# Input LayerNorm source, row-max storage in the masked cross-attention softmax, and the hand-offs of the input tile in a hand-synchronised decoder block

A Trainium2 kernel in raw Bass, reviewed for correctness before it was run.

## The reference

~~~python
import numpy as np
import jax
import jax.numpy as jnp
def _softmax(x, axis=-1):
    return jax.nn.softmax(x, axis=axis)
def _gelu(x):
    return jax.nn.gelu(x, approximate=True)
def _silu(x):
    return jax.nn.silu(x)
def _sigmoid(x):
    return jax.nn.sigmoid(x)
def _layernorm(x, axis=-1, eps=1e-05):
    m = jnp.mean(x, axis=axis, keepdims=True)
    v = jnp.var(x, axis=axis, keepdims=True)
    return (x - m) / jnp.sqrt(v + eps)
def _scatter_add(tgt, idx, src, axis=0):
    return tgt.at[idx].add(src)
def _segment_sum(src, seg, n):
    return jax.ops.segment_sum(src, seg, n)
kernel_name = 'mk_decoder_preln_d1_seqx_r8_fc74ea'
def setup_inputs(seed: int=0):
    np.random.seed(seed)
    _w = jnp.asarray
    def _rec_inputs():
        import jax
        import jax.numpy as jnp
        _rk = jax.random.key(seed)
        x = 7.22e-05 + 1 * jax.random.normal(jax.random.fold_in(_rk, 1), (128, 64, 128), jnp.float32)
        _lenS = 64 - jax.random.randint(jax.random.fold_in(_rk, 7), (128,), 0, max(1, 64 // 4) + 1, jnp.int32)
        _lenS2 = 64 - jax.random.randint(jax.random.fold_in(_rk, 8), (128,), 0, max(1, 64 // 4) + 1, jnp.int32)
        _ctx_1024P = jax.random.normal(jax.random.fold_in(_rk, 11), (128, 16, 128), jnp.float32)
        _ctx_1024c = jax.random.dirichlet(jax.random.fold_in(_rk, 511), 0.3 * jnp.ones((16,), jnp.float32), (128, 64))
        _ctx_1024t = jnp.einsum('bsk,bkd->bsd', _ctx_1024c, _ctx_1024P)
        _ctx_1024t = _ctx_1024t * jax.lax.rsqrt(jnp.mean(jnp.square(_ctx_1024t)) + 1e-12) * 0.953939
        ctx_1024 = 4.13588e-05 + 0.999923 * (_ctx_1024t + 0.3 * jax.random.normal(jax.random.fold_in(_rk, 611), (128, 64, 128), jnp.float32))
        return (x, ctx_1024)
    x, ctx_1024 = _rec_inputs()
    def _L0_attn_setup():
        import jax, jax.numpy as jnp
        import numpy as np
        DIM = 128
        NUM_HEADS = 16
        DIM_HEAD = 64
        POOL = 8
        SCALE = DIM_HEAD ** (-0.5)
        key = jax.random.key(seed)
        k1, k2, k3, k4 = jax.random.split(key, 4)
        inner = NUM_HEADS * DIM_HEAD
        x = jax.random.normal(k1, (4, 512, DIM), dtype=jnp.float32)
        Wqkv = jax.random.normal(k2, (DIM, 3 * inner), dtype=jnp.float32) * DIM ** (-0.5)
        Wo = jax.random.normal(k3, (inner, DIM), dtype=jnp.float32) * inner ** (-0.5)
        bo = jax.random.normal(k4, (DIM,), dtype=jnp.float32) * 0.01
        return {'x': x, 'Wqkv': Wqkv, 'Wo': Wo, 'bo': bo}
    _L0_attn_all = _L0_attn_setup()
    _L0_attn_in = {k: v for k, v in _L0_attn_all.items() if k in ('Wqkv', 'Wo', 'bo')}
    del _L0_attn_all
    def _L0_xattn_setup():
        import jax, jax.numpy as jnp
        import numpy as np
        N_HEADS = 16
        D_MODEL = 128
        D_K = D_MODEL // N_HEADS
        NEG_INF = -1000000000.0
        def _split_heads(x):
            B, S, _ = x.shape
            return x.reshape(B, S, N_HEADS, D_K).transpose(0, 2, 1, 3)
        key = jax.random.key(seed)
        ks = jax.random.split(key, 7)
        B, S, D = (4, 256, D_MODEL)
        scale = 1.0 / np.sqrt(D)
        return {'query': jax.random.normal(ks[0], (B, S, D), dtype=jnp.float32), 'key': jax.random.normal(ks[1], (B, S, D), dtype=jnp.float32), 'value': jax.random.normal(ks[2], (B, S, D), dtype=jnp.float32), 'Wq': jax.random.normal(ks[3], (D, D), dtype=jnp.float32) * scale, 'Wk': jax.random.normal(ks[4], (D, D), dtype=jnp.float32) * scale, 'Wv': jax.random.normal(ks[5], (D, D), dtype=jnp.float32) * scale, 'Wo': jax.random.normal(ks[6], (D, D), dtype=jnp.float32) * scale}
    _L0_xattn_all = _L0_xattn_setup()
    _L0_xattn_in = {k: v for k, v in _L0_xattn_all.items() if k in ('Wq', 'Wk', 'Wv', 'Wo')}
    del _L0_xattn_all
    def _L0_ffn_setup():
        import jax, jax.numpy as jnp
        import numpy as np
        DIM = 128
        E = 16
        TOPK = 2
        G = 4
        TOPK_G = 2
        INTER = 64
        N_SHARED = 2
        ROUTE_SCALE = 1.0
        def _gate(xf, gate_w, gate_b):
            scores = xf @ gate_w.T
            scores = jax.nn.softmax(scores.astype(jnp.float32), axis=-1)
            orig = scores
            scores = scores + gate_b
            T = xf.shape[0]
            sg = scores.reshape(T, G, E // G)
            group_scores = jax.lax.top_k(sg, 2)[0].sum(-1)
            _, gidx = jax.lax.top_k(group_scores, TOPK_G)
            keep = jax.nn.one_hot(gidx, G).sum(axis=1) > 0
            sg = jnp.where(keep[:, :, None], sg, -jnp.inf)
            scores = sg.reshape(T, E)
            _, idx = jax.lax.top_k(scores, TOPK)
            weights = jnp.take_along_axis(orig, idx, axis=1)
            weights = (weights * ROUTE_SCALE).astype(xf.dtype)
            return (weights, idx)
        key = jax.random.key(seed)
        ks = jax.random.split(key, 16)
        s = lambda fan_in: 1.0 / np.sqrt(fan_in)
        inp = {'x': jax.random.normal(ks[0], (4, 128, DIM), dtype=jnp.float32), 'gate_w': jax.random.normal(ks[1], (E, DIM), dtype=jnp.float32) * s(DIM), 'gate_b': jnp.zeros((E,), dtype=jnp.float32), 'We1': jax.random.normal(ks[2], (E, DIM, INTER), dtype=jnp.float32) * s(DIM), 'be1': jnp.zeros((E, INTER), dtype=jnp.float32), 'We2': jax.random.normal(ks[3], (E, INTER, DIM), dtype=jnp.float32) * s(INTER), 'be2': jnp.zeros((E, DIM), dtype=jnp.float32), 'We3': jax.random.normal(ks[4], (E, DIM, INTER), dtype=jnp.float32) * s(DIM), 'be3': jnp.zeros((E, INTER), dtype=jnp.float32), 'ws1': jax.random.normal(ks[5], (DIM, N_SHARED * INTER), dtype=jnp.float32) * s(DIM), 'bs1': jnp.zeros((N_SHARED * INTER,), dtype=jnp.float32), 'ws2': jax.random.normal(ks[6], (N_SHARED * INTER, DIM), dtype=jnp.float32) * s(N_SHARED * INTER), 'bs2': jnp.zeros((DIM,), dtype=jnp.float32), 'ws3': jax.random.normal(ks[7], (DIM, N_SHARED * INTER), dtype=jnp.float32) * s(DIM), 'bs3': jnp.zeros((N_SHARED * INTER,), dtype=jnp.float32)}
        return inp
    _L0_ffn_all = _L0_ffn_setup()
    _L0_ffn_in = {k: v for k, v in _L0_ffn_all.items() if k in ('gate_w', 'gate_b', 'We1', 'be1', 'We2', 'be2', 'We3', 'be3', 'ws1', 'bs1', 'ws2', 'bs2', 'ws3', 'bs3')}
    del _L0_ffn_all
    return {'x': x, 'ctx_1024': ctx_1024, 'L0_attn_Wqkv': _L0_attn_in['Wqkv'], 'L0_attn_Wo': _L0_attn_in['Wo'], 'L0_attn_bo': _L0_attn_in['bo'], 'L0_xattn_Wq': _L0_xattn_in['Wq'], 'L0_xattn_Wk': _L0_xattn_in['Wk'], 'L0_xattn_Wv': _L0_xattn_in['Wv'], 'L0_xattn_Wo': _L0_xattn_in['Wo'], 'L0_ffn_gate_w': _L0_ffn_in['gate_w'], 'L0_ffn_gate_b': _L0_ffn_in['gate_b'], 'L0_ffn_We1': _L0_ffn_in['We1'], 'L0_ffn_be1': _L0_ffn_in['be1'], 'L0_ffn_We2': _L0_ffn_in['We2'], 'L0_ffn_be2': _L0_ffn_in['be2'], 'L0_ffn_We3': _L0_ffn_in['We3'], 'L0_ffn_be3': _L0_ffn_in['be3'], 'L0_ffn_ws1': _L0_ffn_in['ws1'], 'L0_ffn_bs1': _L0_ffn_in['bs1'], 'L0_ffn_ws2': _L0_ffn_in['ws2'], 'L0_ffn_bs2': _L0_ffn_in['bs2'], 'L0_ffn_ws3': _L0_ffn_in['ws3'], 'L0_ffn_bs3': _L0_ffn_in['bs3']}
def reference(x, ctx_1024, L0_attn_Wqkv, L0_attn_Wo, L0_attn_bo, L0_xattn_Wq, L0_xattn_Wk, L0_xattn_Wv, L0_xattn_Wo, L0_ffn_gate_w, L0_ffn_gate_b, L0_ffn_We1, L0_ffn_be1, L0_ffn_We2, L0_ffn_be2, L0_ffn_We3, L0_ffn_be3, L0_ffn_ws1, L0_ffn_bs1, L0_ffn_ws2, L0_ffn_bs2, L0_ffn_ws3, L0_ffn_bs3):
    import jax
    import jax.numpy as jnp
    def _L0_attn_ref(x, Wqkv, Wo, bo):
        import jax, jax.numpy as jnp
        import numpy as np
        DIM = 128
        NUM_HEADS = 16
        DIM_HEAD = 64
        POOL = 8
        SCALE = DIM_HEAD ** (-0.5)
        b, t, _ = x.shape
        h, d = (NUM_HEADS, DIM_HEAD)
        qkv = x @ Wqkv
        qkv = qkv.reshape(b, t, 3, h, d)
        qkv = jnp.transpose(qkv, (2, 0, 3, 1, 4))
        q, k, v = (qkv[0], qkv[1], qkv[2])
        agent = q.reshape(b, h, POOL, t // POOL, d).mean(axis=3)
        s1 = jnp.einsum('bhid,bhjd->bhij', agent * SCALE, k)
        p1 = jax.nn.softmax(s1, axis=-1)
        v_agent = jnp.einsum('bhij,bhjd->bhid', p1, v)
        s2 = jnp.einsum('bhid,bhjd->bhij', q * SCALE, agent)
        p2 = jax.nn.softmax(s2, axis=-1)
        out = jnp.einsum('bhij,bhjd->bhid', p2, v_agent)
        out = jnp.transpose(out, (0, 2, 1, 3)).reshape(b, t, h * d)
        return out @ Wo + bo
    def _L0_xattn_ref(query, key, value, Wq, Wk, Wv, Wo):
        import jax, jax.numpy as jnp
        import numpy as np
        N_HEADS = 16
        D_MODEL = 128
        D_K = D_MODEL // N_HEADS
        NEG_INF = -1000000000.0
        def _split_heads(x):
            B, S, _ = x.shape
            return x.reshape(B, S, N_HEADS, D_K).transpose(0, 2, 1, 3)
        B, S, D = query.shape
        Q = _split_heads(query @ Wq.T)
        K = _split_heads(key @ Wk.T)
        V = _split_heads(value @ Wv.T)
        scores = jnp.einsum('bhqd,bhkd->bhqk', Q, K) / jnp.sqrt(jnp.float32(D_K))
        causal = jnp.where(jnp.tril(jnp.ones((S, S), dtype=bool)), 0.0, NEG_INF).astype(scores.dtype)
        scores = scores + causal[None, None, :, :]
        attn = jax.nn.softmax(scores, axis=-1)
        heads = jnp.einsum('bhqk,bhkd->bhqd', attn, V)
        concat = heads.transpose(0, 2, 1, 3).reshape(B, S, D)
        out = concat @ Wo.T
        return out
    def _L0_ffn_ref(x, gate_w, gate_b, We1, be1, We2, be2, We3, be3, ws1, bs1, ws2, bs2, ws3, bs3):
        import jax, jax.numpy as jnp
        import numpy as np
        DIM = 128
        E = 16
        TOPK = 2
        G = 4
        TOPK_G = 2
        INTER = 64
        N_SHARED = 2
        ROUTE_SCALE = 1.0
        def _gate(xf, gate_w, gate_b):
            scores = xf @ gate_w.T
            scores = jax.nn.softmax(scores.astype(jnp.float32), axis=-1)
            orig = scores
            scores = scores + gate_b
            T = xf.shape[0]
            sg = scores.reshape(T, G, E // G)
            group_scores = jax.lax.top_k(sg, 2)[0].sum(-1)
            _, gidx = jax.lax.top_k(group_scores, TOPK_G)
            keep = jax.nn.one_hot(gidx, G).sum(axis=1) > 0
            sg = jnp.where(keep[:, :, None], sg, -jnp.inf)
            scores = sg.reshape(T, E)
            _, idx = jax.lax.top_k(scores, TOPK)
            weights = jnp.take_along_axis(orig, idx, axis=1)
            weights = (weights * ROUTE_SCALE).astype(xf.dtype)
            return (weights, idx)
        shape = x.shape
        xf = x.reshape(-1, DIM)
        weights, idx = _gate(xf, gate_w, gate_b)
        combine = (jax.nn.one_hot(idx, E, dtype=xf.dtype) * weights[..., None]).sum(1)
        h1 = jnp.einsum('td,edi->tei', xf, We1) + be1
        h3 = jnp.einsum('td,edi->tei', xf, We3) + be3
        h = jax.nn.silu(h1) * h3
        yo = jnp.einsum('tei,eid->ted', h, We2) + be2
        y = jnp.einsum('te,ted->td', combine, yo)
        z = jax.nn.silu(xf @ ws1 + bs1) * (xf @ ws3 + bs3) @ ws2 + bs2
        return (y + z).reshape(shape)
    x = x + _L0_attn_ref(_layernorm(x, axis=-1), L0_attn_Wqkv, L0_attn_Wo, L0_attn_bo)
    x = x + _L0_xattn_ref(_layernorm(x, axis=-1), ctx_1024, ctx_1024, L0_xattn_Wq, L0_xattn_Wk, L0_xattn_Wv, L0_xattn_Wo)
    x = x + _L0_ffn_ref(_layernorm(x, axis=-1), L0_ffn_gate_w, L0_ffn_gate_b, L0_ffn_We1, L0_ffn_be1, L0_ffn_We2, L0_ffn_be2, L0_ffn_We3, L0_ffn_be3, L0_ffn_ws1, L0_ffn_bs1, L0_ffn_ws2, L0_ffn_bs2, L0_ffn_ws3, L0_ffn_bs3)
    return x
_drawn_inputs = setup_inputs
def setup_inputs(seed=0):
    import zlib
    import numpy as np
    out = dict(_drawn_inputs(seed))
    spreads = {'L0_ffn_gate_b': (0.0, 0.1),
     'L0_ffn_be1': (0.0, 0.636),
     'L0_ffn_be2': (0.0, 0.412),
     'L0_ffn_be3': (0.0, 0.661),
     'L0_ffn_bs1': (0.0, 0.1),
     'L0_ffn_bs2': (0.0, 0.1),
     'L0_ffn_bs3': (0.0, 0.1)}
    factors = {'L0_attn_bo': 4.568}
    for name, (base, spread) in spreads.items():
        noise = np.random.default_rng([zlib.crc32(name.encode()), seed]).standard_normal(out[name].shape)
        drawn = base * np.exp(spread * noise) if base else spread * noise
        out[name] = jnp.asarray(drawn.astype(out[name].dtype))
    for name, factor in factors.items():
        out[name] = (out[name] * factor).astype(out[name].dtype)
    return out
~~~

## The kernel before

This version failed with a data race:

~~~text
RaceCondition: Single-core race (core 0)
WRITE(mx) without proper synchronization with prior op READ(mx) which is DVE instruction #77, but this WRITE is only synchronized with DVE instructions through #76.
Prior Instruction I-1757 : DVE TensorTensor wait:S[vec]>=R[DVE_tmp_1754] out=[dt.float32@M_set:[[4096, 128], [1, 1024]]] in=[dt.float32@slot1_set:[[1024, 128], [1, 1024]], dt.float32@mx_set:[[16, 128], [1, 16], [0, 64]]] op=AluOpType.subtract  update:S[dx_ready]++1
Current Instruction I-1759 : DVE TensorReduce wait:S[main2_full]>=R[DVE_tmp_1750] out=[dt.float32@mx_set:[[16, 128], [1, 16]]] in=[dt.float32@slot2_set:[[1024, 128], [64, 16], [1, 64]]] op=AluOpType.max axis=AxisListType.X  update:S[vec]++1
~~~

Parts that the change does not touch are left out, as marked.

~~~python
import numpy as np
import concourse.bass as bass
from concourse import mybir
from contextlib import ExitStack
def decoder_block(nc, x, ctx_in, Wqkv, Wo_a, bo, Wq, Wk, Wv, Wo_x, gate_w, gate_b,
                  We1, be1, We2, be2, We3, be3, ws1, bs1, ws2, bs2, ws3, bs3, out):
    fp32, bf16 = mybir.dt.float32, mybir.dt.bfloat16
    ALU, ACT, AX = mybir.AluOpType, mybir.ActivationFunctionType, mybir.AxisListType.X
    B, S, D = x.shape
    P = 128
    GB = 16
    GROUPS = B // GB
    TOK = GB * S
    T = TOK // P
    QT = 4
    Q = T // QT
    H, POOL, DH = 16, 8, 64
    HI = H * POOL
    XH, XC = 16, 8
    HALF = XH // 2
    E, EG, EI = 16, 4, 64
    EP = E // 2
    CH = 512
    CHUNKS = TOK // CH
    EPS = 1e-5
    AGENT_SCALE = DH ** -0.5 / (S // POOL)
    X_SCALE = XC ** -0.5
    MASKED = -1e9 / X_SCALE
    FAR, FARTHER = 1e30, 1e32
# ... lines 30 to 44 left out
    RINGS = {"main": (main, 3), "side": (side, 1), "rows": (rows, 1)}
# ... lines 46 to 50 left out
    with ExitStack() as ctx:
        def sb(name, shape, dt=fp32):
            return ctx.enter_context(nc.sbuf_tensor(name, shape, dt))
        def sem(name):
            return ctx.enter_context(nc.semaphore(name))
        Kx = sb("Kx", [P, XH, TOK])
        wqkv = Kx[:, 0:3, :].rearrange("p a n -> p (a n)")
        wT = Kx[:, 3:6, :].rearrange("p a (b n) -> p (a b) n", n=P)
# ... lines 59 to 69 left out
        b1 = sb("b1", [P, EP + 1])
        b3 = sb("b3", [P, EP + 1])
        b2x = sb("b2x", [P, D])
        gwT = sb("gwT", [P, E])
        gb = sb("gb", [P, E])
        bo_b = sb("bo_b", [P, D])
        ident = sb("ident", [P, P])
        identb = sb("identb", [P, P], bf16)
        maskb = sb("maskb", [P, HALF, S], bf16)
        parity = sb("parity", [P, XH, XC])
        bones = sb("bones", [P, 2, 2, XC])
        onehot3 = sb("onehot3", [P, E], bf16)
        spread = sb("spread", [P, EP, 2, EI], bf16)
        lower = sb("lower", [P, EG, EG])
        down = sb("down", [P, E])
        mhalf = sb("mhalf", [P, T])
        xin = sb("xin", [P, T, D])
        cin = sb("cin", [P, T, D])
        xr = sb("xr", [P, T, D])
        xn = sb("xn", [P, T, D])
        xo = xn
        xnT = sb("xnT", [P, TOK + S])
        stats = sb("stats", [P, T, 6])
        mean, mean2, diff, diff2, sqd, sqd2 = [sb(f"norm{k}", [P, T]) for k in range(6)]
        ve = sb("ve", [P, T])
        rstd = sb("rstd", [P, T])
        pooled = sb("pooled", [P, GB * POOL])
        M = sb("M", [P, 2, GB, HI])
        e1 = sb("e1", [P, 8, S])
        m1 = sb("m1", [P, 8])
        l1 = sb("l1", [P, 8])
        r1 = sb("r1", [P, GB])
        e2 = sb("e2", [P, QT, HI])
        m2 = sb("m2", [P, QT * H])
        l2 = sb("l2", [P, QT * H])
        r2 = sb("r2", [P, QT * H])
        p1T = sb("p1T", [P, QT, 2, HI])
        p2T = sb("p2T", [P, TOK])
        PX = sb("PX", [P, GB, HI])
        UT = sb("UT", [P, GB, HI])
        U = sb("U", [P, GB, D])
        ctxT = sb("ctxT", [P, TOK])
        KT = p2T
        QTs = ctxT
        Vb = sb("Vb", [P, T, XH // 2, 2, 2 * XC])
        mx = sb("mx", [P, XH])
        pr = M[:, 0].rearrange("p b h -> p (b h)").rearrange("p (k h s) -> p k h s", k=2, s=S)
        pT = M[:, 1].rearrange("p b h -> p (b h)").rearrange("p (k j q) -> p k j q", k=2, q=P)
        rl = sb("rl", [P, 2, P])
        On = sb("On", [P, 2, 2, P])
        g1 = sb("g1", [P, T])
        g2 = sb("g2", [P, T])
        gs = sb("gs", [P, T * EG])
        rank = sb("rank", [P, T * EG])
        keep = sb("keep", [P, T * EG])
        kb = sb("kb", [P, T * EG])
        TE = T * E
        ga, gex, orig, sc = [p2T[:, TE * k:TE * k + TE].rearrange("p (t e) -> p t e", e=E) for k in range(4)]
        gta, gtb = [p2T[:, TE * k:TE * k + TE].rearrange("p (t a b) -> p t a b", a=EG, b=EG) for k in (4, 5)]
        ps6 = p2T[:, TE * 6:TE * 6 + T * EG * 6].rearrange("p (k n) -> p k n", n=6)
        tv = e2[:, 0, :].rearrange("p (t e) -> p t e", e=E)
        oh = e2[:, 1:3, :].rearrange("p k (t e) -> p k t e", e=E)
        comb = sb("comb", [P, T, P])
        combs = sb("combs", [P, T, P], bf16)
        flat = [a[:].rearrange("p b h -> p (b h)") for a in (PX, UT, U)]
        sil = flat[0][:, 0:2 * CH].rearrange("p (k n) -> p k n", k=2)
        hid = flat[0][:, 2 * CH:4 * CH].rearrange("p (k n) -> p k n", k=2)
        hT = flat[1][:, 0:2 * CH].rearrange("p (k n) -> p k n", k=2)
        combT = flat[1][:, 2 * CH:4 * CH]
        combsT = flat[2][:, 0:CH].bitcast(bf16)
        slot = [ctx.enter_context(nc.psum_tensor(f"slot{k}", [P, 1024], fp32)) for k in range(3)]
        side_b = ctx.enter_context(nc.psum_tensor("side_b", [P, 512], fp32))
        rows_b = ctx.enter_context(nc.psum_tensor("rows_b", [P, 512], fp32))
        bank = {"main": slot, "side": [side_b], "rows": [rows_b]}
        full = {(r, k): sem(f"{r}{k}_full") for r, (_, n) in RINGS.items() for k in range(n)}
        loaded_w = sem("loaded_w")
        loaded_m = sem("loaded_m")
        const_step = sem("const_step")
        consts = sem("consts")
        setup_ps = sem("setup_ps")
        setup_cp = sem("setup_cp")
        weights_up = sem("weights_up")
        spread_wo = sem("spread_wo")
        x_loaded = sem("x_loaded")
        c_loaded = sem("c_loaded")
        xr_ready = sem("xr_ready")
        var_ready = sem("var_ready")
        rstd_ready = sem("rstd_ready")
        xn_ready = sem("xn_ready")
        xnT_ready = sem("xnT_ready")
        ctxT_ready = sem("ctxT_ready")
# ... lines 161 to 193 left out
        VEC_LINKS = 67
# ... lines 195 to 201 left out
        HS = (EP + 1) * CHUNKS
# ... lines 203 to 219 left out
        def wait_free(pe, g, name):
            ring, k, use, _ = place[name]
            if use:
                before = RINGS[ring][0][RINGS[ring][1] * (use - 1) + k]
                signal, per, n = read[before]
                pe.wait_ge(signal, g * per + n + 1)
            elif ring == "rows":
                pe.wait_ge(out_ready, CHUNKS * g)
            else:
                pe.wait_ge(hT_ready, HS * g)
        def wait_full(eng, g, name):
            ring, k, use, per = place[name]
            eng.wait_ge(full[ring, k], g * per + use + 1)
        def fulled(name):
            return full[place[name][:2]]
        SETUP = [("T", s) for s in range(3)] + [("W", s) for s in range(6)] + [("X", 0)]
        @block.sync
        def _(sp):
            sp.dma_start(wqkv, Wqkv).then_inc(loaded_w, 16)
            sp.dma_start(woa, Wo_a.rearrange("(b p) d -> p b d", p=P)).then_inc(loaded_w, 16)
            for n, w in enumerate((Wq, Wk, Wv, Wo_x)):
                sp.dma_start(xw[:, n, :], w).then_inc(loaded_w, 16)
            sp.dma_start(gw, gate_w).then_inc(loaded_w, 16)
            sp.dma_start(gb[:], gate_b.partition_broadcast(P)).then_inc(loaded_m, 16)
            sp.dma_start(bo_b[:], bo.partition_broadcast(P)).then_inc(loaded_m, 16)
            for w_sb, we, ws in ((w1, We1, ws1), (w3, We3, ws3)):
                sp.dma_start(w_sb[:, 0:E, :], we.rearrange("e d i -> d e i")).then_inc(loaded_m, 16)
                sp.dma_start(w_sb[:, E:E + 2, :], ws.rearrange("d (e i) -> d e i", i=EI)).then_inc(loaded_m, 16)
            sp.dma_start(w2[:, 0:EP, :], We2.rearrange("(p a) i d -> (a i) p d", a=2)).then_inc(loaded_m, 16)
            sp.dma_start(w2[:, EP, :], ws2).then_inc(loaded_m, 16)
            with nc.allow_non_contiguous_dma("biases, a column each, once"):
                for b_sb, be, bs in ((b1, be1, bs1), (b3, be3, bs3)):
                    sp.dma_start(b_sb[:, 0:EP], be.rearrange("(p a) i -> (a i) p", a=2)).then_inc(loaded_m, 16)
                    sp.dma_start(b_sb[:, EP:EP + 1], bs.rearrange("(p a) -> p a", a=1)).then_inc(loaded_m, 16)
            sp.wait_ge(consts, 1)
            sp.dma_start(b2x[0:E, :], be2).then_inc(loaded_m, 16)
            sp.dma_start(b2x[E:E + 1, :], bs2.rearrange("(a d) -> a d", a=1)).then_inc(loaded_m, 16)
            sp.wait_ge(setup_cp, len(SETUP))
            for s in range(2):
                for b in range(2):
                    for gq in range(4):
                        sp.dma_start(woM[32 * gq + 16 * b:32 * gq + 16 * b + 16, s, b, :],
                                     xwT[64 * s + 16 * gq:64 * s + 16 * gq + 16, 3, :]).then_inc(spread_wo, 16)
            sp.wait_ge(consts, 3)
            with sp.Fori(0, GROUPS) as g:
                sp.wait_ge(xr_ready, g)
                sp.dma_start(xin[:], x_v[bass.ds(g, 1)].rearrange("a p t d -> (a p) t d")).then_inc(x_loaded, 16)
                sp.wait_ge(pr_ready, T * g)
                sp.dma_start(cin[:], c_v[bass.ds(g, 1)].rearrange("a p t d -> (a p) t d")).then_inc(c_loaded, 16)
                sp.wait_ge(KT_ready, g + 1)
                for h in range(XH):
                    sp.dma_start(Kx[XC * h:XC * h + XC, h, :], KT[XC * h:XC * h + XC, :]).then_inc(Kx_ready, 16)
        @block.gpsimd
        def _(pool):
            steps = [0]
            def step(ins):
                steps[0] += 1
                ins.then_inc(const_step, 1)
                pool.wait_ge(const_step, steps[0])
            step(nc.gpsimd.memset(b2x[:], 0.0))
            nc.gpsimd.memset(mhalf[:], -0.5).then_inc(consts, 1)
            nc.gpsimd.memset(woM[:], 0.0)
            nc.gpsimd.memset(p1T[:], 0.0)
            nc.gpsimd.memset(xnT[:, TOK:TOK + S], 0.0)
            nc.gpsimd.memset(combs[:], 0.0)
            nc.gpsimd.memset(comb[:], 0.0)
            nc.gpsimd.memset(ident[:], 0.0)
            nc.gpsimd.memset(onehot3[:], 0.0)
            nc.gpsimd.memset(maskb[:], 0.0)
            nc.gpsimd.memset(lower[:], 1.0)
            nc.gpsimd.memset(parity[:], 0.0)
            step(nc.gpsimd.memset(bones[:], 0.0))
            nc.gpsimd.memset(comb[:, :, E:E + 1], 1.0)
            nc.gpsimd.iota(down[:], pattern=[[-1, E]], base=E, channel_multiplier=0,
                           allow_small_or_imprecise_dtypes=True)
            step(nc.gpsimd.affine_select(out=ident[:], in_=ident[:], compare_op=ALU.not_equal, fill=1.0, base=0,
                                         pattern=[[-1, P]], channel_multiplier=1))
            for k in range(3):
                step(nc.gpsimd.affine_select(out=onehot3[:], in_=onehot3[:], compare_op=ALU.not_equal, fill=1.0,
                                             base=-E * k, pattern=[[-1, E]], channel_multiplier=1))
            step(nc.gpsimd.affine_select(out=lower[:], in_=lower[:], compare_op=ALU.is_gt, fill=0.0, base=0,
                                         pattern=[[1, EG], [-1, EG]], channel_multiplier=0))
            for r in range(2):
                rr = slice(64 * r, 64 * r + 64)
                step(nc.gpsimd.affine_select(out=maskb[rr], in_=maskb[rr], compare_op=ALU.is_ge, fill=MASKED, base=0,
                                             pattern=[[0, HALF], [-1, S]], channel_multiplier=1))
                step(nc.gpsimd.memset(parity[rr].rearrange("p (j a) c -> p j a c", a=2)[:, :, r, :], 1.0))
                step(nc.gpsimd.memset(bones[rr, :, r, :], 1.0))
            nc.gpsimd.tensor_copy(identb[:], ident[:]).then_inc(const_step, 1)
            steps[0] += 1
            nc.gpsimd.tensor_copy(spread[:].rearrange("r p a i -> r (p a) i"),
                                  onehot3[:].unsqueeze(2).to_broadcast([P, E, EI])).then_inc(const_step, 1)
            steps[0] += 1
            pool.wait_ge(const_step, steps[0])
# ... lines 314 to 318 left out
            with pool.Fori(0, GROUPS) as g:
                pool.wait_ge(x_loaded, 16 * g + 16)
                pool.wait_ge(out_ready, Q * g)
                nc.gpsimd.tensor_tensor(xr[:], xin[:], bo_b[:].unsqueeze(1).to_broadcast([P, T, D]),
                                        ALU.add).then_inc(xr_ready, 1)
                for n in range(3):
                    pool.wait_ge(var_ready, 3 * g + n + 1)
                    nc.gpsimd.tensor_tensor(rstd[:], ve[:], mhalf[:], ALU.pow).then_inc(rstd_ready, 1)
                for q in range(Q):
                    pool.wait_ge(out_ready, Q * g + q + 1)
# ... lines 329 to 332 left out
        def _(pe):
# ... lines 334 to 336 left out
            for n, (kind, s) in enumerate(SETUP):
# ... lines 338 to 344 left out
                elif kind == "W":
                    if s == 0:
                        pe.wait_ge(setup_cp, 3)
                    for k in range(8):
# ... lines 349 to 353 left out
                        last = mm(dst[:, c0:c0 + P], a, b, start=True, stop=True)
                else:
                    for k in range(4):
                        nc.tensor.transpose(dst[:, P * k:P * k + P], xw[:, k, :], ident[:])
# ... lines 358 to 362 left out
            with pe.Fori(0, GROUPS) as g:
                def transposes(name, src):
                    wait_free(pe, g, name)
                    for t in range(T):
                        last = nc.tensor.transpose(ps(name)[:, P * t:P * t + P], src[:, t, :], ident[:])
                    last.then_inc(fulled(name), 1)
                pe.wait_ge(xn_ready, 3 * g + 1)
                transposes("xnT1", xn)
                pe.wait_ge(c_loaded, 16 * g + 16)
                transposes("ctxT", cin)
# ... lines 373 to 387 left out
                for n in range(4):
                    wait_free(pe, g, f"M{n}")
                    for k in range(8):
                        A = A1 if n < 2 else A2
# ... lines 392 to 411 left out
                for q in range(Q):
# ... lines 413 to 425 left out
                    for t in range(QT):
                        last = mm(ps(f"PX{q}")[:, 256 * t:256 * t + 256], xn[:, QT * q + t, :],
                                  p1T[:, t, :, :], start=True, stop=True)
                    last.then_inc(fulled(f"PX{q}"), 1)
# ... lines 430 to 444 left out
                for q in range(Q):
# ... lines 446 to 451 left out
                    last.then_inc(fulled(f"Ya{q}"), 1)
                pe.wait_ge(xn_ready, 3 * g + 2)
                transposes("xnT2", xn)
                wait_free(pe, g, "QT")
                pe.wait_ge(xnT_ready, 3 * g + 2)
# ... lines 457 to 460 left out
                pe.wait_ge(QT_ready, g + 1)
                pe.wait_ge(Kx_ready, 16 * XH * g + 16 * XH)
                pe.wait_ge(V_ready, 2 * g + 2)
                def scores(t):
# ... lines 465 to 476 left out
                def turn(t):
                    name = f"PT{t}"
                    wait_free(pe, g, name)
                    pe.wait_ge(pr_ready, T * g + t + 1)
                    src = pr[:, t % 2, :, :].rearrange("p h s -> p (h s)")
                    for j in range(8):
                        last = nc.tensor.transpose(ps(name)[:, P * j:P * j + P], src[:, P * j:P * j + P], ident[:])
                    last.then_inc(fulled(name), 1)
                def values(t):
# ... lines 486 to 517 left out
                project(T - 1)
                pe.wait_ge(xn_ready, 3 * g + 3)
                transposes("xnT3", xn)
                pe.wait_ge(xnT_ready, 3 * g + 3)
                wait_free(pe, g, "gate")
# ... lines 523 to 547 left out
                up(0, EP)
                for name, src, idn, dst in (("combT", comb, ident, None), ("combS", combs, identb, None)):
                    wait_free(pe, g, name)
                    if name == "combT":
                        pe.wait_ge(comb_ready, g + 1)
                    dst = ps(name)[:] if name == "combT" else ps(name)[:, 0:512].bitcast(bf16)
                    for t in range(T):
                        last = nc.tensor.transpose(dst[:, P * t:P * t + P], src[:, t, :], idn[:])
                    last.then_inc(fulled(name), 1)
                pe.wait_ge(combT_ready, 2 * g + 2)
# ... lines 558 to 570 left out
        def _(act):
            cp = nc.scalar.copy
            for n, (kind, s) in enumerate(SETUP):
                act.wait_ge(setup_ps, n + 1)
                src = slot[n % 3][:].rearrange("p (k d) -> p k d", d=P)
                if kind == "T":
                    cp(wT[:, 8 * s:8 * s + 8, :], src).then_inc(setup_cp, 1)
                elif kind == "W":
                    dst = (A1, A2, Wvo)[s // 2]
                    cp(dst[:, 8 * (s % 2):8 * (s % 2) + 8, :].rearrange("p (k r) d -> p r k d", r=2),
                       src.rearrange("p (r k) d -> p r k d", r=2)).then_inc(setup_cp, 1)
                else:
                    cp(xwT[:], src[:, 0:4, :])
                    cp(gwT[:], slot[n % 3][:, 512:512 + E]).then_inc(setup_cp, 1)
            act.wait_ge(consts, 2)
            act.wait_ge(loaded_m, 16 * 14)
            with act.Fori(0, GROUPS) as g:
                def moved(name, dst, ready, src=None):
                    wait_full(act, g, name)
                    cp(dst, ps(name)[:] if src is None else src).then_inc(ready, 1)
                moved("xnT1", xnT[:, 0:TOK], xnT_ready)
                moved("ctxT", ctxT[:], ctxT_ready)
# ... lines 593 to 596 left out
                for q in range(Q):
# ... lines 598 to 601 left out
                    wait_full(act, g, f"p1T{q}")
                    src = ps(f"p1T{q}")[:, 0:512].rearrange("p (t h) -> p t h", h=HI)
                    cp(p1T[0:64, :, 0, :], src[0:64])
                    cp(p1T[64:128, :, 1, :], src[64:128]).then_inc(p1T_ready, 1)
                    if q == 0:
                        act.wait_ge(Kx_ready, 16 * XH * g + 16 * XH)
                    moved(f"p2T{q}", p2T[:, 512 * q:512 * q + 512], p2T_ready, ps(f"p2T{q}")[:, 0:512])
                    moved(f"PX{q}", PX[:, 8 * q:8 * q + 8, :], PX_ready,
                          ps(f"PX{q}")[:].rearrange("p (b h) -> p b h", h=HI))
                for n in range(2):
                    moved(f"UT{n}", UT[:, :, 64 * n:64 * n + 64].rearrange("p b (h i) -> p h b i", i=POOL), UT_ready,
                          ps(f"UT{n}")[:].rearrange("p (h b i) -> p h b i", b=GB, i=POOL))
                moved("xnT2", xnT[:, 0:TOK], xnT_ready)
                moved("QT", QTs[:], QT_ready)
                for t in range(T + 1):
                    if t < T:
                        act.wait_ge(dx_ready, T * g + t + 1)
                        nc.scalar.activation(pr[:, t % 2], pr[:, t % 2], ACT.Exp, scale=X_SCALE).then_inc(pr_ready, 1)
                    if t >= 1:
                        u = t - 1
                        if u >= 2:
                            wait_full(act, g, f"OL{u - 2}")
                        moved(f"PT{u}", pT[:, u % 2], pT_ready,
                              ps(f"PT{u}")[:].rearrange("p (j q) -> p j q", q=P))
                moved("xnT3", xnT[:, 0:TOK], xnT_ready)
                act.wait_ge(dg_ready, g + 1)
                nc.scalar.activation(gex, ga, ACT.Exp).then_inc(gex_ready, 1)
                def silu(c, n):
                    p = order[n]
                    name = f"H{c}_{p}"
                    wait_full(act, g, name)
                    k = (EP + 1) * c + n
                    if k >= 2:
                        act.wait_ge(hT_ready, (EP + 1) * CHUNKS * g + k - 1)
                    nc.scalar.activation(sil[:, n_of(c, n) % 2, :], ps(name)[:, 0:512], ACT.Silu,
                                         bias=b1[:, p:p + 1]).then_inc(sil_ready, 1)
                silu(0, 0)
                moved("combT", combT, combT_ready)
                moved("combS", combsT, combT_ready, ps("combS")[:, 0:512].bitcast(bf16))
                for n in range(1, EP + 1):
                    silu(0, n)
                for n in range(EP + 1):
                    silu(1, n)
        @block.vector
        def _(dve):
            V = nc.vector
            with dve.Fori(0, GROUPS) as g:
                links = [0]
                def link(ins):
                    links[0] += 1
                    ins.then_inc(vec, 1)
                    dve.wait_ge(vec, VEC_LINKS * g + links[0])
                def norm(n):
                    for t in range(T):
                        last = V.bn_stats(stats[:, t, :], xr[:, t, :])
                    link(last)
                    even, odd = stats[:, :, 0:3], stats[:, :, 3:6]
                    V.tensor_tensor(mean2[:], even[:, :, 1], odd[:, :, 1], ALU.add)
                    V.tensor_tensor(diff[:], even[:, :, 1], odd[:, :, 1], ALU.subtract)
                    link(V.tensor_tensor(sqd[:], even[:, :, 2], odd[:, :, 2], ALU.add))
                    V.tensor_scalar(mean[:], mean2[:], 0.5, None, ALU.mult)
                    V.tensor_tensor(diff2[:], diff[:], diff[:], ALU.mult)
                    link(V.tensor_scalar(sqd2[:], sqd[:], 1.0 / D, EPS, ALU.mult, ALU.add))
                    V.scalar_tensor_tensor(ve[:], diff2[:], 0.25, sqd2[:], ALU.mult, ALU.add).then_inc(var_ready, 1)
                    dve.wait_ge(rstd_ready, 3 * g + n + 1)
                    if n == 0:
                        dve.wait_ge(stored, 16 * Q * g)
                    for t in range(T):
                        last = V.tensor_scalar(xn[:, t, :], xr[:, t, :], mean[:, t:t + 1], rstd[:, t:t + 1],
                                               ALU.subtract, ALU.mult)
                    last.then_inc(xn_ready, 1)
                def b3d(ap, shape):
                    return ap.to_broadcast(shape)
                dve.wait_ge(xr_ready, g + 1)
                norm(0)
                for v in range(2):
                    wait_full(dve, g, f"V{v}")
                    for r in range(2):
                        last = V.tensor_tensor(
                            Vb[:, QT * v:QT * v + QT, :, r, :],
                            ps(f"V{v}")[:].rearrange("p (t a j c) -> p t a j c", a=2, j=XH // 2, c=16)[:, :, r],
                            parity[:].rearrange("p (j a) c -> p j (a c)", a=2).unsqueeze(1).to_broadcast(
                                [P, QT, XH // 2, 16]), ALU.mult)
                    last.then_inc(V_ready, 1)
                    if v == 0:
                        dve.wait_ge(xnT_ready, 3 * g + 1)
                        V.tensor_reduce(pooled[:], xnT[:, 0:TOK].rearrange("p (k s) -> p k s", s=S // POOL), AX,
                                        ALU.add).then_inc(pooled_ready, 1)
                for n in (1, 3):
                    wait_full(dve, g, f"M{n}")
                    V.tensor_copy(M[:, n // 2, :, 64:128].rearrange("p b (h i) -> p h b i", i=POOL),
                                  ps(f"M{n}")[:].rearrange("p (h b i) -> p h b i", b=GB, i=POOL)).then_inc(Md_ready, 1)
                for q in range(Q):
                    wait_full(dve, g, f"s1_{q}")
                    s1 = ps(f"s1_{q}")[:].rearrange("p (b s) -> p b s", s=P)[:, :, 0:S]
                    link(V.tensor_reduce(m1[:], s1, AX, ALU.max))
                    if q:
                        wait_full(dve, g, f"p1T{q - 1}")
                    V.tensor_tensor(e1[:], s1, m1[:].unsqueeze(2).to_broadcast([P, 8, S]),
                                    ALU.subtract).then_inc(d1_ready, 1)
                    wait_full(dve, g, f"s2_{q}")
                    s2 = ps(f"s2_{q}")[:, 0:512].rearrange("p (k i) -> p k i", i=POOL)
                    e2v = e2[:].rearrange("p t (h i) -> p (t h) i", i=POOL)
                    link(V.tensor_reduce(m2[:], s2, AX, ALU.max))
                    if q:
                        wait_full(dve, g, f"p2T{q - 1}")
                    V.tensor_tensor(e2v, s2, m2[:].unsqueeze(2).to_broadcast([P, QT * H, POOL]),
                                    ALU.subtract).then_inc(d2_ready, 1)
                    dve.wait_ge(e1_ready, Q * g + q + 1)
                    link(V.tensor_reduce(l1[:], e1[:], AX, ALU.add))
                    V.reciprocal(r1[:, 8 * q:8 * q + 8], l1[:])
                    dve.wait_ge(e2_ready, Q * g + q + 1)
                    link(V.tensor_reduce(l2[:], e2v, AX, ALU.add))
                    link(V.reciprocal(r2[:], l2[:]))
                    V.tensor_tensor(e2v, e2v, r2[:].unsqueeze(2).to_broadcast([P, QT * H, POOL]),
                                    ALU.mult).then_inc(p2_ready, 1)
                for q in range(Q):
                    wait_full(dve, g, f"U{q}")
                    V.tensor_tensor(U[:, 8 * q:8 * q + 8, :], ps(f"U{q}")[:].rearrange("p (b d) -> p b d", d=D),
                                    r1[:, 8 * q:8 * q + 8].unsqueeze(2).to_broadcast([P, 8, D]),
                                    ALU.mult).then_inc(U_ready, 1)
                def add_rows(name, q, dst):
                    wait_full(dve, g, name)
                    return V.tensor_tensor(dst[:, QT * q:QT * q + QT, :], xr[:, QT * q:QT * q + QT, :],
                                           ps(name)[:].rearrange("p (t d) -> p t d", d=D), ALU.add)
                for q in range(Q):
                    add_rows(f"Ya{q}", q, xr).then_inc(attn_added, 1)
                dve.wait_ge(attn_added, Q * g + Q)
                norm(1)
                def softmax_in(t):
                    wait_full(dve, g, f"S{t}")
                    sv = ps(f"S{t}")[:].rearrange("p (h s) -> p h s", s=S)
                    link(V.tensor_reduce(mx[:], sv, AX, ALU.max))
                    if t >= 2:
                        wait_full(dve, g, f"PT{t - 2}")
                    V.tensor_tensor(pr[:, t % 2], sv, mx[:].unsqueeze(2).to_broadcast([P, XH, S]),
                                    ALU.subtract).then_inc(dx_ready, 1)
                def normalise(t):
                    name = f"OL{t}"
                    wait_full(dve, g, name)
                    link(V.reciprocal(rl[:].rearrange("p s q -> p (s q)"), ps(name)[:, 256:512]))
                    V.tensor_tensor(On[:, t % 2].rearrange("p s q -> p (s q)"), ps(name)[:, 0:256],
                                    rl[:].rearrange("p s q -> p (s q)"), ALU.mult).then_inc(On_ready, 1)
                for t in range(T + 2):
                    if t < T:
                        softmax_in(t)
                    if t >= 2:
                        normalise(t - 2)
                    if t - 2 == QT:
                        add_rows("Yx0", 0, xr).then_inc(xattn_added, 1)
                add_rows("Yx1", 1, xr).then_inc(xattn_added, 1)
                dve.wait_ge(xattn_added, Q * g + Q)
                norm(2)
                wait_full(dve, g, "gate")
                lg = ps("gate")[:, 0:T * E].rearrange("p (t e) -> p t e", e=E)
                te = [P, T, E]
                link(V.tensor_reduce(g1[:], lg, AX, ALU.max))
                V.tensor_tensor(ga, lg, g1[:].unsqueeze(2).to_broadcast(te), ALU.subtract).then_inc(dg_ready, 1)
                dve.wait_ge(gex_ready, g + 1)
                link(V.tensor_reduce(g1[:], gex, AX, ALU.add))
                link(V.reciprocal(g2[:], g1[:]))
                link(V.tensor_tensor(orig, gex, g2[:].unsqueeze(2).to_broadcast(te), ALU.mult))
                link(V.tensor_tensor(sc, orig, gb[:].unsqueeze(1).to_broadcast(te), ALU.add))
                sg = sc.rearrange("p t (g e) -> p (t g) e", e=EG)
                V.tensor_tensor(ps6[:, :, 0:2], sg[:, :, 0:2], sg[:, :, 2:4], ALU.add)
                V.tensor_tensor(ps6[:, :, 2:4], sg[:, :, 0:3:2], sg[:, :, 1:4:2], ALU.add)
                V.tensor_tensor(ps6[:, :, 4:5], sg[:, :, 0:1], sg[:, :, 3:4], ALU.add)
                link(V.tensor_tensor(ps6[:, :, 5:6], sg[:, :, 1:2], sg[:, :, 2:3], ALU.add))
                link(V.tensor_reduce(gs[:], ps6, AX, ALU.max))
                gsv = gs[:].rearrange("p (t g) -> p t g", g=EG)
                gg = [P, T, EG, EG]
                other, own = gsv.unsqueeze(2).to_broadcast(gg), gsv.unsqueeze(3).to_broadcast(gg)
                V.tensor_tensor(gta, other, own, ALU.is_gt)
                link(V.tensor_tensor(gtb, other, own, ALU.is_equal))
                link(V.tensor_tensor(gtb, gtb, lower[:].unsqueeze(1).to_broadcast(gg), ALU.mult))
                link(V.tensor_tensor(gta, gta, gtb, ALU.add))
                link(V.tensor_reduce(rank[:], gta.rearrange("p t a b -> p (t a) b"), AX, ALU.add))
                link(V.tensor_scalar(keep[:], rank[:], 2.0, None, ALU.is_lt))
                link(V.tensor_scalar(kb[:], keep[:], FAR, -FAR, ALU.mult, ALU.add))
                tg = tv.rearrange("p t (g e) -> p (t g) e", e=EG)
                ge = [P, T * EG, EG]
                link(V.tensor_tensor(tg, sg, keep[:].unsqueeze(2).to_broadcast(ge), ALU.mult))
                link(V.tensor_tensor(tg, tg, kb[:].unsqueeze(2).to_broadcast(ge), ALU.add))
                for k in range(2):
                    link(V.tensor_reduce(g1[:], tv, AX, ALU.max))
                    link(V.tensor_tensor(oh[:, k], tv, g1[:].unsqueeze(2).to_broadcast(te), ALU.is_equal))
                    link(V.tensor_tensor(oh[:, k], oh[:, k], down[:].unsqueeze(1).to_broadcast(te), ALU.mult))
                    link(V.tensor_reduce(g2[:], oh[:, k], AX, ALU.max))
                    link(V.tensor_tensor(oh[:, k], oh[:, k], g2[:].unsqueeze(2).to_broadcast(te), ALU.is_equal))
                    if k == 0:
                        link(V.scalar_tensor_tensor(tv, oh[:, 0], -FARTHER, tv, ALU.mult, ALU.add))
# ... lines 793 to 800 left out
                def hidden(c, n):
                    p = order[n]
                    k = n_of(c, n)
                    name = f"H{c}_{p}"
                    wait_full(dve, g, name)
                    dve.wait_ge(sil_ready, (EP + 1) * CHUNKS * g + k + 1)
                    shared = p == EP
                    if shared:
                        if c:
                            wait_full(dve, g, "Ym0")
                        V.scalar_tensor_tensor(hT[:, n % 2, :], ps(name)[:, 512:1024], b3[:, p:p + 1],
                                               sil[:, k % 2, :], ALU.add, ALU.mult).then_inc(hT_ready, 1)
                        return
                    V.scalar_tensor_tensor(hid[:, n % 2, :], ps(name)[:, 512:1024], b3[:, p:p + 1],
                                           sil[:, k % 2, :], ALU.add, ALU.mult).then_inc(hid_ready, 1)
                    dve.wait_ge(hid_ready, EP * (CHUNKS * g + c) + p + 1)
                    wait_full(dve, g, f"C{c}_{p}")
                    V.tensor_tensor(hT[:, n % 2, :], hid[:, n % 2, :], ps(f"C{c}_{p}")[:], ALU.mult).then_inc(hT_ready, 1)
                for c in range(CHUNKS):
# ... lines 820 to 823 left out
_INS = ['x', 'ctx_1024', 'L0_attn_Wqkv', 'L0_attn_Wo', 'L0_attn_bo', 'L0_xattn_Wq', 'L0_xattn_Wk', 'L0_xattn_Wv',
        'L0_xattn_Wo', 'L0_ffn_gate_w', 'L0_ffn_gate_b', 'L0_ffn_We1', 'L0_ffn_be1', 'L0_ffn_We2', 'L0_ffn_be2',
        'L0_ffn_We3', 'L0_ffn_be3', 'L0_ffn_ws1', 'L0_ffn_bs1', 'L0_ffn_ws2', 'L0_ffn_bs2', 'L0_ffn_ws3', 'L0_ffn_bs3']
def kernel(**inputs):
# ... lines 828 to 831 left out
    for name in _INS:
        a = np.ascontiguousarray(inputs[name])
        arrays[f"in_{name}"] = a
        args.append(nc.dram_tensor(f"in_{name}", a.shape, mybir.dt.from_np(a.dtype), kind="ExternalInput").ap())
    out = nc.dram_tensor("out_x", arrays["in_x"].shape, mybir.dt.float32, kind="ExternalOutput").ap()
# ... lines 837 to 840 left out
~~~

## The change

The change gives the cross-attention row maxima two buffers, so that one tile's maximum can be written while the previous tile's subtraction may still be reading its own. It also makes the first LayerNorm read the raw input `xin` instead of `xr`, which already carries the attention output bias, as the reference requires. The Vector engine now waits for the input load itself and runs `norm(0)` beside GpSimd's bias add. The next input load is held until the previous trip's norms are finished, since `xin` has gained a second reader.

~~~diff
--- before.py
+++ after.py
@@ -111,9 +111,9 @@
         ctxT = sb("ctxT", [P, TOK])
         KT = p2T
         QTs = ctxT
         Vb = sb("Vb", [P, T, XH // 2, 2, 2 * XC])
-        mx = sb("mx", [P, XH])
+        mx = sb("mx", [P, 2, XH])
         pr = M[:, 0].rearrange("p b h -> p (b h)").rearrange("p (k h s) -> p k h s", k=2, s=S)
         pT = M[:, 1].rearrange("p b h -> p (b h)").rearrange("p (k j q) -> p k j q", k=2, q=P)
         rl = sb("rl", [P, 2, P])
         On = sb("On", [P, 2, 2, P])
@@ -261,9 +261,9 @@
                         sp.dma_start(woM[32 * gq + 16 * b:32 * gq + 16 * b + 16, s, b, :],
                                      xwT[64 * s + 16 * gq:64 * s + 16 * gq + 16, 3, :]).then_inc(spread_wo, 16)
             sp.wait_ge(consts, 3)
             with sp.Fori(0, GROUPS) as g:
-                sp.wait_ge(xr_ready, g)
+                sp.wait_ge(xn_ready, 3 * g)
                 sp.dma_start(xin[:], x_v[bass.ds(g, 1)].rearrange("a p t d -> (a p) t d")).then_inc(x_loaded, 16)
                 sp.wait_ge(pr_ready, T * g)
                 sp.dma_start(cin[:], c_v[bass.ds(g, 1)].rearrange("a p t d -> (a p) t d")).then_inc(c_loaded, 16)
                 sp.wait_ge(KT_ready, g + 1)
@@ -651,10 +651,11 @@
                     links[0] += 1
                     ins.then_inc(vec, 1)
                     dve.wait_ge(vec, VEC_LINKS * g + links[0])
                 def norm(n):
+                    src = xin if n == 0 else xr
                     for t in range(T):
-                        last = V.bn_stats(stats[:, t, :], xr[:, t, :])
+                        last = V.bn_stats(stats[:, t, :], src[:, t, :])
                     link(last)
                     even, odd = stats[:, :, 0:3], stats[:, :, 3:6]
                     V.tensor_tensor(mean2[:], even[:, :, 1], odd[:, :, 1], ALU.add)
                     V.tensor_tensor(diff[:], even[:, :, 1], odd[:, :, 1], ALU.subtract)
@@ -666,15 +667,16 @@
                     dve.wait_ge(rstd_ready, 3 * g + n + 1)
                     if n == 0:
                         dve.wait_ge(stored, 16 * Q * g)
                     for t in range(T):
-                        last = V.tensor_scalar(xn[:, t, :], xr[:, t, :], mean[:, t:t + 1], rstd[:, t:t + 1],
+                        last = V.tensor_scalar(xn[:, t, :], src[:, t, :], mean[:, t:t + 1], rstd[:, t:t + 1],
                                                ALU.subtract, ALU.mult)
                     last.then_inc(xn_ready, 1)
                 def b3d(ap, shape):
                     return ap.to_broadcast(shape)
+                dve.wait_ge(x_loaded, 16 * g + 16)
+                norm(0)
                 dve.wait_ge(xr_ready, g + 1)
-                norm(0)
                 for v in range(2):
                     wait_full(dve, g, f"V{v}")
                     for r in range(2):
                         last = V.tensor_tensor(
@@ -730,12 +732,12 @@
                 norm(1)
                 def softmax_in(t):
                     wait_full(dve, g, f"S{t}")
                     sv = ps(f"S{t}")[:].rearrange("p (h s) -> p h s", s=S)
-                    link(V.tensor_reduce(mx[:], sv, AX, ALU.max))
+                    link(V.tensor_reduce(mx[:, t % 2], sv, AX, ALU.max))
                     if t >= 2:
                         wait_full(dve, g, f"PT{t - 2}")
-                    V.tensor_tensor(pr[:, t % 2], sv, mx[:].unsqueeze(2).to_broadcast([P, XH, S]),
+                    V.tensor_tensor(pr[:, t % 2], sv, mx[:, t % 2].unsqueeze(2).to_broadcast([P, XH, S]),
                                     ALU.subtract).then_inc(dx_ready, 1)
                 def normalise(t):
                     name = f"OL{t}"
                     wait_full(dve, g, name)
~~~

## The check

The check is the build for the chip, then a run in the instruction-level simulator with its race detector on. The run must end, and the outputs must be finite and agree with the reference within bounds. The ways it can end:

A. it passes
B. a data race: two accesses to the same memory (SBUF, PSUM or DRAM) that nothing orders, a PSUM bank conflict among them
C. a semaphore race: a wait that different increments can meet, or an increment or clear that is not ordered with a wait and can change what the wait sees
D. deadlock or hang: instructions wait on each other for ever, whether the build finds the cycle, the simulator stops, or the run times out
E. NaN or inf turns up in an output or on the way
F. wrong values: finite, but they differ from the reference by more than the check allows
G. a read of memory that was never written or still holds another tile's data, or an access out of bounds
H. the build refuses the kernel: no space, an operand or instruction that the hardware rules do not allow, or a check of the builder such as low-precision accumulation
I. the chip stops the program with an error

## The review, before the run

Constants: TOK=1024, T=8, Q=2, GROUPS=8.

**`mx`.** Only the Vector engine writes and reads it. The reported pair was the subtract of tile 0 (DVE #77) against the reduce of tile 1, with the last observed tick at #76.
- The reduce of tile t now writes `mx[:, t % 2]`, whose last reader is the subtract of tile t-2.
- Between them stands tile t-1's `link(V.tensor_reduce(mx[:, t % 2], ...))`. Its wait covers every earlier DVE instruction, the t-2 subtract included.
- Across trips dozens of links intervene.
- The slice is `[P, XH]`, as before.

**`xin`.** The DMA writes it; GpSimd's bias add and DVE `norm(0)` read it.
- Read after write: both readers wait for `x_loaded` at `16 * g + 16`, with one DMA of 16 per trip.
- Write after read: SP waits `xn_ready >= 3 * g`, and three norms per trip give exactly 3. The first of those increments sits on the last `xin` read of `norm(0)`.
- GpSimd's read is covered through `dve.wait_ge(xr_ready, g + 1)`, which precedes `norm(1)` and `norm(2)`.
- The next `x_loaded` increment cannot arrive before both waiters have passed.

**`xr`.** GpSimd overwrites it after `out_ready >= Q * g`, behind all of the previous trip's DVE reads. DVE first touches it at `Ya0`, after the `xr_ready` wait.

**`xn`, `ve`, `rstd`, `stats`.** `norm(0)` still waits `stored >= 16 * Q * g` before it writes `xn`. `ve` is rewritten only after the previous `rstd_ready`, and `rstd` only after a later `var_ready`. `stats` and `mean` are separated by links.

**Constants.** `parity` is read after the `xr_ready` wait. `norm(0)` needs no constant on DVE.

**Deadlock.** The input load gives up some prefetch, but nothing in trip g-1 needs trip g's load. SP's later wait on `pr_ready` at T*g is already met by then. GpSimd's bias add precedes its `pow` and needs this trip's input load and the previous trip's outputs.

**Code past the old stop.** The old run ended at tile 1 of the first trip, so the remainder deserves suspicion.
- `rl`: for tiles 2 to 7 a softmax link separates one `normalise` from the next. At loop steps 8 and 9 there is none. Order then comes from `wait_full(dve, g, name)` on `OL6` and `OL7`. If `OL` lives in the one-bank side ring, PE cannot refill it before `On_ready` of the previous tile. The ring lists are hidden, but 512 columns fit that bank exactly.
- Gate chain: `g1`, `g2`, `tv` and `oh` are linked at each step. The `g1` rewrite after `ga` is ordered by `gex_ready`.
- `hid`: the `hid_ready` wait of step n-1 covers the product of step n-2. `p + 1` counts correctly if the shared expert comes first, which `up(0, EP)` suggests.
- Visible links: 9 + 10 + 8 + 8 + 26 = 61. `VEC_LINKS = 67` leaves six for the hidden combine lines, which is plausible.

**Space.** `mx` grows by 64 bytes per partition. Estimating the hidden weight tensors, the total is about 207 KiB. The Trainium skill's SBUF page gives about 208 KiB usable, so this is close but should fit.

**Numerics.** The reference normalises `x` without `bo`, and `bo` is scaled by 4.568, so `norm(0)` on `xr` would have been wrong. It now matches. `norm(1)` and `norm(2)` correctly use the residual. The mean and variance merge of the even and odd halves is right: 0.25·diff² + sum/D + eps. The top-2 tie handling follows the reference.

**Least trusted place.** The `rl` reuse at the drained end of the cross-attention loop, together with the hidden PE schedule and combine lines, which the previous run never reached.

Chances: A 65, B 13, C 2, D 4, E 2, F 9, G 1, H 3, I 1.

Forecast: A.

## The result

The version passed the check.

## Why

**Row maxima.** The earlier run decides what had to be repaired. A `TensorTensor` reading `mx` was DVE instruction #77, and the next `TensorReduce` writing `mx` was ordered only through #76.

The Vector code up to that point counts as follows:
- `norm(0)`: 23 instructions.
- The `V` and `pooled` block: 5.
- The `M` copies: 2.
- Two passes of nine in the agent softmax: 18.
- `U` and `Ya`: 2 each.
- `norm(1)`: 23, which makes 75.

So #76 is tile 0's reduce, which carries the `link`, and #77 is tile 0's subtract. The writer is tile 1's reduce. Its only wait was for `S1`, and that does not depend on tile 0's subtract.

After the change, `link(V.tensor_reduce(mx[:, t % 2], sv, AX, ALU.max))` overwrites what tile t-2 read. Tile t-1's linked reduce lies between the two. The tool's "through #76" shows that an observed instruction also covers the earlier ones of its engine, so that link covers the subtract of t-2.

The wait on `PT{t - 2}` could not have done this, because it stands after the reduce. Indexing only one of the two uses by `t % 2`, with the other fixed at half 0, would have made the subtract take the wrong maxima on odd tiles or read an unwritten half (not run).

**Input tile.** `xin` gained a second reader, `norm(0)`, and three edges hold it.
- Both readers wait for `x_loaded` at `16 * g + 16`.
- The next load waits at `sp.wait_ge(xn_ready, 3 * g)`. Three norms per trip give 3, and the first of them ends after the last read in `norm(0)`.
- GpSimd's bias add is covered because `dve.wait_ge(xr_ready, g + 1)` comes before `norm(1)` and `norm(2)`.

Leaving `sp.wait_ge(xr_ready, g)` in place would have named GpSimd's read alone. The Vector engine's reads would then have rested on an indirect path: SP waits for `KT_ready` in the trip before, the keys in `KT` come from the transposes of `cin`, and the PE makes those after `pe.wait_ge(xn_ready, 3 * g + 1)`. The projection and its increment are in lines left out (not run).

**Moved wait.** `norm(0)` no longer touches `xr`. For `xr`, the wait for `xr_ready` precedes `add_rows(f"Ya{q}", q, xr)`.

**Progress.** In code order SP's load stands at the head of trip g and the norms of trip g-1 stand before the Vector engine's trip g. SP waits for norms that need no load of trip g, so no cycle arises.

**Numbers.** The reference normalises plain `x`, while `xr` is `x` plus `bo`. `src = xin if n == 0 else xr` restores that for the first norm only. The later norms rightly take the residual. The earlier run stopped at the race, so nothing shown says whether the old source would have exceeded the bounds.

**Link count.** The change adds and removes no `link`, so `VEC_LINKS = 67` needed no adjustment. The visible links come to 61, and the pass over eight trips supports the rest.

**Not settled.** The evidence does not isolate the two repairs, since no run has only one of them. What orders `rl` between the last three `normalise` calls (tiles 5, 6 and 7) rests on the PE schedule and ring placement in lines left out. The pass shows that it holds, not by which line.

## On a chip

The pass leaves open how near the results come to the bounds on silicon: the Trainium skill's page "ScalarE: Activation LUTs" says the engine evaluates functions such as `Exp` by piecewise cubics with a finite error budget. A small error in the gate could change which expert wins a near tie, which is an inference from the code. No chip run is shown.

## The review in hindsight

The forecast was right. The deciding step was naming, for each half of `mx`, its last reader (the subtract of tile t-2) and finding a linked instruction between that reader and the new write. The same was done for `xin`, with one edge for each of its two readers rather than one for the buffer.

Two statements were left without their support. "The reported pair was the subtract of tile 0" was given without a count, though the visible Vector code gives 75 instructions before that softmax and so confirms it. "Its wait covers every earlier DVE instruction" was asserted plainly, although the words "through #76" in the race report were there to back it.

The largest doubt, `rl` at the drained end of the loop, was a fair one: it has the same shape as the `mx` fault, and the ordering there depends on lines left out.

## What to carry to other kernels

When a race report names a buffer rewritten by the engine that read it, find the last wait that engine passed and which instructions it covers. With a second buffer, check that a wait which covers the old read lies between that read and the write that returns to the same half.
When a change gives a buffer a new reader, check the release of its next fill against every reader, and turn the count into numbers per trip. A release that was right for one reader need not cover the second.
